# A change to a kernel

A Trainium2 kernel in Tile for eight cores. Each change is traced through the code before it is run; then its result is given, and at the end why.

## The reference

~~~python
import numpy as np
import jax
import jax.numpy as jnp
def _softmax(x, axis=-1):
    return jax.nn.softmax(x, axis=axis)
def _gelu(x):
    return jax.nn.gelu(x, approximate=True)
def _silu(x):
    return jax.nn.silu(x)
def _sigmoid(x):
    return jax.nn.sigmoid(x)
def _layernorm(x, axis=-1, eps=1e-05):
    m = jnp.mean(x, axis=axis, keepdims=True)
    v = jnp.var(x, axis=axis, keepdims=True)
    return (x - m) / jnp.sqrt(v + eps)
def _scatter_add(tgt, idx, src, axis=0):
    return tgt.at[idx].add(src)
def _segment_sum(src, seg, n):
    return jax.ops.segment_sum(src, seg, n)
kernel_name = 'mk_seq_postln_d1_jaxref_r8_2de4f1'
def setup_float32(seed: int=0):
    np.random.seed(seed)
    _w = jnp.asarray
    def _L0_attn_setup():
        import jax, jax.numpy as jnp
        import numpy as np
        B, S, D = (8, 512, 128)
        H, DK, DV, L = (8, 64, 64, 32)
        key = jax.random.key(0)
        ks = jax.random.split(key, 6)
        x = jax.random.normal(ks[0], (B, S, D), dtype=jnp.float32)
        sd = 1.0 / np.sqrt(D)
        Wq = jax.random.normal(ks[1], (D, H * DK), dtype=jnp.float32) * sd
        Wk = jax.random.normal(ks[2], (D, H * DK), dtype=jnp.float32) * sd
        Wv = jax.random.normal(ks[3], (D, H * DV), dtype=jnp.float32) * sd
        betas = jax.random.normal(ks[4], (1, H, 1, DV), dtype=jnp.float32)
        Wo = jax.random.normal(ks[5], (H * DV, D), dtype=jnp.float32) * (1.0 / np.sqrt(H * DV))
        return {'x': x, 'Wq': Wq, 'Wk': Wk, 'Wv': Wv, 'betas': betas, 'Wo': Wo}
    _L0_attn_in = _L0_attn_setup()
    def _L0_ffn_setup():
        import jax, jax.numpy as jnp
        import numpy as np
        B, S, H, F, E = (4, 256, 128, 512, 8)
        key = jax.random.key(0)
        ks = jax.random.split(key, 8)
        s = 1.0 / np.sqrt(H)
        sf = 1.0 / np.sqrt(F)
        return {'x': jax.random.normal(ks[0], (B, S, H), jnp.float32), 'wr': jax.random.uniform(ks[1], (H, E), jnp.float32, -s, s), 'br': jax.random.uniform(ks[2], (E,), jnp.float32, -s, s), 'w1': jax.random.uniform(ks[3], (E, H, F), jnp.float32, -s, s), 'b1': jax.random.uniform(ks[4], (E, F), jnp.float32, -s, s), 'w2': jax.random.uniform(ks[5], (E, F, H), jnp.float32, -sf, sf), 'b2': jax.random.uniform(ks[6], (E, H), jnp.float32, -sf, sf)}
    _L0_ffn_in = _L0_ffn_setup()
    _d = {'L0_attn_x': _L0_attn_in['x'], 'L0_attn_Wq': _L0_attn_in['Wq'], 'L0_attn_Wk': _L0_attn_in['Wk'], 'L0_attn_Wv': _L0_attn_in['Wv'], 'L0_attn_betas': _L0_attn_in['betas'], 'L0_attn_Wo': _L0_attn_in['Wo'], 'L0_ffn_wr': _L0_ffn_in['wr'], 'L0_ffn_br': _L0_ffn_in['br'], 'L0_ffn_w1': _L0_ffn_in['w1'], 'L0_ffn_b1': _L0_ffn_in['b1'], 'L0_ffn_w2': _L0_ffn_in['w2'], 'L0_ffn_b2': _L0_ffn_in['b2']}
    _x0 = _d['L0_attn_x']
    _d['L0_attn_x'] = jax.random.normal(jax.random.fold_in(jax.random.key(0), 1), (1, 2048, 128), dtype=_x0.dtype)
    del _x0
    return _d
def reference_float32(L0_attn_x, L0_attn_Wq, L0_attn_Wk, L0_attn_Wv, L0_attn_betas, L0_attn_Wo, L0_ffn_wr, L0_ffn_br, L0_ffn_w1, L0_ffn_b1, L0_ffn_w2, L0_ffn_b2):
    def _L0_attn_ref(x, Wq, Wk, Wv, betas, Wo):
        import jax, jax.numpy as jnp
        import numpy as np
        B, S, D = (8, 512, 128)
        H, DK, DV, L = (8, 64, 64, 32)
        b, s, d = x.shape
        n_seq = s // L
        xs = x.reshape(b, n_seq, L, d)
        def proj(W, dh):
            p = xs @ W
            return p.reshape(b, n_seq, L, H, dh).transpose(1, 0, 3, 2, 4)
        q = proj(Wq, DK)
        k = proj(Wk, DK)
        v = proj(Wv, DV)
        scale = 1.0 / np.sqrt(DK)
        gate = jax.nn.sigmoid(betas)
        mem0 = jnp.zeros((b, H, DK, DV), dtype=x.dtype)
        z0 = jnp.ones((b, H, DK, 1), dtype=x.dtype) / DK
        def step(carry, inp):
            mem, z = carry
            q_s, k_s, v_s = inp
            sq = jax.nn.elu(q_s) + 1.0
            att_mem = sq @ mem / (sq @ z)
            sk = jax.nn.elu(k_s) + 1.0
            mem = mem + jnp.einsum('bhlk,bhlv->bhkv', sk, v_s)
            z = z + sk.sum(axis=-2, keepdims=True).transpose(0, 1, 3, 2)
            att_dot = jax.nn.softmax(jnp.einsum('bhik,bhjk->bhij', q_s, k_s) * scale, axis=-1)
            att = att_dot @ v_s
            att = gate * att_mem + (1.0 - gate) * att
            return ((mem, z), att)
        _, outs = jax.lax.scan(step, (mem0, z0), (q, k, v))
        out = outs.transpose(1, 0, 3, 2, 4).reshape(b, s, H * DV)
        return out @ Wo
    def _L0_ffn_ref(x, wr, br, w1, b1, w2, b2):
        import jax, jax.numpy as jnp
        import numpy as np
        B, S, H, F, E = (4, 256, 128, 512, 8)
        scores = jnp.einsum('bsh,he->bse', x, wr) + br
        expert_id = jnp.argmax(scores, axis=-1)
        h = jnp.einsum('bsh,ehf->ebsf', x, w1) + b1[:, None, None, :]
        h = jax.nn.gelu(h, approximate=False)
        y = jnp.einsum('ebsf,efh->ebsh', h, w2) + b2[:, None, None, :]
        one_hot = jax.nn.one_hot(expert_id, E, dtype=x.dtype)
        out = jnp.einsum('ebsh,bse->bsh', y, one_hot)
        return out
    x = L0_attn_x
    x = _layernorm(x + _L0_attn_ref(x, L0_attn_Wq, L0_attn_Wk, L0_attn_Wv, L0_attn_betas, L0_attn_Wo), axis=-1)
    x = _layernorm(x + _L0_ffn_ref(x, L0_ffn_wr, L0_ffn_br, L0_ffn_w1, L0_ffn_b1, L0_ffn_w2, L0_ffn_b2), axis=-1)
    return x
_drawn_inputs = setup_float32
def setup_float32(seed=0):
    import zlib
    import numpy as np
    out = dict(_drawn_inputs(seed))
    spreads = {}
    factors = {'L0_ffn_b1': 3.144}
    for name, (base, spread) in spreads.items():
        noise = np.random.default_rng([zlib.crc32(name.encode()), seed]).standard_normal(out[name].shape)
        drawn = base * np.exp(spread * noise) if base else spread * noise
        out[name] = jnp.asarray(drawn.astype(out[name].dtype))
    for name, factor in factors.items():
        out[name] = (out[name] * factor).astype(out[name].dtype)
    return out
def setup_inputs():
    return {k: jnp.asarray(v).astype(jnp.bfloat16) for k, v in setup_float32(0).items()}
def reference(**inputs):
    out = reference_float32(**{k: v.astype(jnp.float32) for k, v in inputs.items()})
    return jax.tree.map(lambda v: v.astype(jnp.bfloat16), out)
~~~

## The kernel

This version passes the check below.

~~~python
import numpy as np
import ml_dtypes
import concourse.bass as bass
from concourse import mybir
BF = mybir.dt.bfloat16
F32 = mybir.dt.float32
U32 = mybir.dt.uint32
AF = mybir.ActivationFunctionType
ALU = mybir.AluOpType
AX = mybir.AxisListType
def input_shard_spec():
    return {"L0_attn_x": (None, ("core_a", "core_b", "hbm"), None)}
CAP = 64
def _consts():
    p = np.arange(128)
    ident = np.eye(128, dtype=np.float32)
    cen = np.concatenate([ident - 1.0 / 128.0, np.zeros((128, 8), np.float32), np.full((128, 4), 1.0 / 128.0, np.float32)], axis=1)
    p4 = 4.0 ** np.arange(8)
    slots = (128.0 + np.arange(64))[None, :] * p4[:, None]
    slots[:, CAP:] = -1.0
    stab = np.broadcast_to(slots.reshape(1, 512), (128, 512))
    small = np.broadcast_to(np.concatenate([np.arange(8.0), p4, np.full(16, 128.0)])[None, :], (128, 32))
    lower = np.where(p[:, None] < p[None, :], 1.0, 0.0)
    blk = np.where(np.arange(8)[:, None] == np.arange(512)[None, :] // 64, 1.0, 0.0)
    z0 = np.zeros((128, 4, 65), np.float32)
    z0[:, :, 64] = 1.0 / 64.0
    win = np.zeros((128, 15, 128), np.float32)
    win[:, 8:] = ident[:, None, :]
    bf = ml_dtypes.bfloat16
    misc = np.concatenate([cen, z0.reshape(128, 260), small, lower], axis=1)
    return misc.astype(bf), stab.astype(bf), blk.astype(bf), win.reshape(128, 1920).astype(bf)
def kernel(tc, ins, outs):
    nc = tc.nc
    x, out = ins["L0_attn_x"], outs[0]
    c_misc, c_k, c_blk, c_win = _consts()
    d_misc = nc.inline_tensor(c_misc, name="cst_misc")
    d_k = nc.inline_tensor(c_k, name="cst_k")
    d_blk = nc.inline_tensor(c_blk, name="cst_blk")
    d_win = nc.inline_tensor(c_win, name="cst_win")
    PE = nc.tensor
    V = nc.vector
    S = nc.scalar
    G = nc.gpsimd
    SY = nc.sync
    with tc.sbuf_pool(name="sb", bufs=1) as sb, tc.psum_pool(name="ps", bufs=1) as ps, tc.manual_schedule():
        PS = ps.tile([128, 4096], F32, offset=0, name="PS")
        def R(b, c0, n):
            return PS[:, b * 512 + c0:b * 512 + c0 + n]
        def RB(b, c0, n):
            return R(b, c0, n // 2).bitcast(BF)
        def R2(b, c0, n):
            return PS[:, b * 512:b * 512 + 1024].rearrange("p (r f) -> p r f", r=2)[:, :, c0:c0 + n]
        def T(shape, name, dt=BF):
            return sb.tile(shape, dt, name=name)
        def T2(shape, name, dt=BF):
            return [sb.tile(shape, dt, name=f"{name}{t}") for t in range(2)]
        xt = T([128, 2, 128], "xt")
        wq = T([128, 512], "wq")
        wk = T([128, 512], "wk")
        wv = T([128, 512], "wv")
        wo = T([128, 4, 128], "wo")
        bet = T([128, 4], "bet")
        wr = T([128, 8], "wr")
        brb = T([128, 8], "brb")
        w1 = T([128, 8, 512], "w1")
        w2 = T([128, 8, 512], "w2")
        b1p = T([128, 512], "b1p")
        b2p = T([128, 128], "b2p")
        idt = T([128, 128], "idt")
        misc = T([128, 560], "misc")
        stab = T([128, 512], "stab")
        blk = T([128, 512], "blk")
        dg = T([128, 8, 128], "dg")
        ident = idt[:]
        cen = misc[:, 0:128]
        cmat = misc[:, 0:136]
        z0 = misc[:, 140:400]
        iota = misc[:, 400:408]
        p4 = misc[:, 408:416]
        base = misc[:, 416:424]
        lower = misc[:, 432:560]
        SY.dma_start(out=xt[:], in_=x[0].rearrange("(t p) f -> p t f", p=128))
        S.dma_start(out=wk[:], in_=ins["L0_attn_Wk"][:, :])
        S.dma_start(out=wv[:], in_=ins["L0_attn_Wv"][:, :])
        SY.dma_start(out=wq[:], in_=ins["L0_attn_Wq"][:, :])
        SY.dma_start(out=bet[:], in_=ins["L0_attn_betas"][0, :, 0, :].rearrange("(c r) d -> (r d) c", r=2))
        SY.dma_start(out=wo[:], in_=ins["L0_attn_Wo"][:, :].rearrange("(c p) f -> p c f", p=128))
        SY.dma_start(out=wr[:], in_=ins["L0_ffn_wr"][:, :])
        SY.dma_start(out=misc[:], in_=d_misc[:, :])
        S.preload_act_table_set("natural_log_exp_and_others")
        inv = T([128, 128], "inv")
        zer = T([128, 260], "zer")
        vg = T2([128, 8, 65], "vg")
        V.memset(inv[:], 1.0 / 128.0)
        ones = T([128, 128], "ones")
        V.memset(ones[:], 1.0)
        V.memset(zer[:], 0.0)
        for t in range(2):
            V.memset(vg[t][:, :, 64:65], 1.0)
        G.memset(idt[:], 0.0)
        G.affine_select(out=idt[:], in_=idt[:], pattern=[[-1, 128]], compare_op=ALU.not_equal, fill=1.0, base=0, channel_multiplier=1)
        pid = G.partition_id()
        G.dma_start(out=dg[:].rearrange("p a b -> p (a b)"), in_=d_win[:, bass.ds(pid * 128, 1024)])
        G.memset(b1p[:], 0.0)
        G.memset(b2p[:], 0.0)
        G.memset(blk[:], 0.0)
        SY.dma_start(out=stab[:], in_=d_k[:, :])
        SY.dma_start(out=blk[0:8, :], in_=d_blk[:, :])
        SY.dma_start(out=brb[:], in_=ins["L0_ffn_br"][:].partition_broadcast(128))
        SY.dma_start(out=b1p[0:8, :], in_=ins["L0_ffn_b1"][:, :])
        SY.dma_start(out=b2p[0:8, :], in_=ins["L0_ffn_b2"][:, :])
        w1d = ins["L0_ffn_w1"][:, :, :].rearrange("e d f -> d e f")
        w2d = ins["L0_ffn_w2"][:, :, :].rearrange("e (p c) h -> p e (c h)", c=4)
        ones4 = ones[:].unsqueeze(1).to_broadcast([128, 4, 128])
        def fill(b, n):
            for _ in range(n):
                PE.matmul(R(b, 0, 512).rearrange("p (a f) -> p a f", a=4), inv[:], ones4, start=True, stop=True)
        def warm(b, c0, k):
            for _ in range(k):
                PE.matmul(R(b, c0, 252).rearrange("p (a f) -> p a f", a=2), inv[:], ones[:, 0:126].unsqueeze(1).to_broadcast([128, 2, 126]), start=False, stop=False, skip_group_check=True)
        def addone(b):
            PE.matmul(R(b, 0, 512).rearrange("p (a f) -> p a f", a=4), inv[:], ones4, start=True, stop=False, skip_group_check=True)
        TK = [slice(0, 128), slice(128, 256)]
        def f4(ap):
            return ap.rearrange("p (a f) -> p a f", a=4)
        fill(7, 2)
        addone(2)
        addone(3)
        for t in range(2):
            PE.transpose(RB(0, 64 * t, 128), xt[:, t, :], ident)
        xT = T([128, 256], "xT")
        V.tensor_copy(xT[:], RB(0, 0, 256))
        sk = T2([128, 512], "sk")
        ek = T2([128, 512], "ek")
        for t in range(2):
            PE.matmul(R(2 + t, 0, 512), xT[:, TK[t]], wk[:], start=False, stop=True, skip_group_check=True)
        for t in range(2):
            PE.matmul(R(4 + t, 0, 512), xT[:, TK[t]], wv[:], start=True, stop=True)
        def v3(t):
            return R(4 + t, 0, 512).rearrange("p (h d) -> p h d", h=8)
        for t in range(2):
            S.activation(ek[t][:], R(2 + t, 0, 512), AF.Exp, bias=-1.0)
            V.scalar_tensor_tensor(sk[t][:], ek[t][:], 1.0, R(2 + t, 0, 512), ALU.min, ALU.max)
        for t in range(2):
            S.activation(vg[t][:, :, 0:64], v3(t), AF.Copy)
        kT = T2([128, 4, 128], "kT")
        qT = T2([128, 4, 128], "qT")
        eq = T2([128, 4, 128], "eq")
        sqT = T2([128, 4, 128], "sqT")
        def proj_k(t):
            for pr in range(4):
                PE.matmul(R(1, pr * 128, 128), wk[:, pr * 128:pr * 128 + 128], xT[:, TK[t]], start=True, stop=True)
        def proj_q(t):
            addone(t)
            for pr in range(4):
                PE.matmul(R(t, pr * 128, 128), wq[:, pr * 128:pr * 128 + 128], xT[:, TK[t]], start=False, stop=(pr == 3), skip_group_check=True)
        def copy_k(t):
            if t == 0:
                V.tensor_copy(kT[t][:], f4(R(1, 0, 512)))
            else:
                S.activation(kT[t][:], f4(R(1, 0, 512)), AF.Copy)
        def copy_q(t):
            S.activation(qT[t][:], f4(R(t, 0, 512)), AF.Copy, bias=-1.0)
        def exp_q(t):
            S.activation(eq[t][:], f4(R(t, 0, 512)), AF.Exp, bias=-1.0)
        def sq(t):
            V.scalar_tensor_tensor(sqT[t][:], eq[t][:], 1.0, f4(R(t, 0, 512)), ALU.min, ALU.max)
        proj_k(0)
        proj_q(0)
        copy_k(0)
        copy_q(0)
        exp_q(0)
        gt2 = T([128, 2, 4], "gt2", F32)
        gate = gt2[:, 0]
        gat1 = gt2[:, 1]
        clo = T([128, 8], "clo")
        woT = T([128, 4, 128], "woT")
        wof = T([128, 4, 128], "wof", F32)
        wsm = T([128, 4, 9], "wsm", F32)
        woat = T([128, 2, 4, 136], "woat")
        wolt = T([128, 2, 4, 8], "wolt")
        grt = T([128, 2, 4, 8], "grt", F32)
        woa = [woat[:, 0], woat[:, 1]]
        wol = [wolt[:, 0], wolt[:, 1]]
        def gates():
            S.activation(gate, bet[:], AF.Exp, scale=-1.0)
        def gates2(i):
            if i == 0:
                V.tensor_scalar(gate, gate, 1.0, None, ALU.add)
            elif i == 1:
                V.reciprocal(gate, gate)
            else:
                V.tensor_scalar(gat1, gate, -1.0, 1.0, ALU.mult, ALU.add)
        def wo_tr():
            for c in range(4):
                PE.transpose(RB(7, 64 * c, 128), wo[:, c, :], ident)
        def wr_mm():
            PE.matmul(R(6, 260, 8), cen, wr[:], start=True, stop=True)
        def wr_hi():
            V.tensor_copy(misc[:, 128:136], R(6, 260, 8))
        def wr_lo():
            V.tensor_tensor(clo[:], R(6, 260, 8), misc[:, 128:136], ALU.subtract)
        def wo_copy():
            S.activation(woT[:], RB(7, 0, 512).rearrange("p (a f) -> p a f", a=4), AF.Copy)
        def wo_mul():
            for c in range(4):
                o = R(6, 272 + c * 16, 9)
                PE.matmul(o, woT[:, c, :], misc[:, 128:137], start=True, stop=False, skip_group_check=True)
                PE.matmul(o[:, 0:8], woT[:, c, :], clo[:], start=False, stop=True, skip_group_check=True)
        def wo_f():
            S.activation(wsm[:], R(6, 272, 64).rearrange("p (a f) -> p a f", a=4)[:, :, 0:9], AF.Copy)
        def wo_gate():
            G.tensor_tensor(wof[:], wo[:], wsm[:, :, 8:9].to_broadcast([128, 4, 128]), ALU.subtract)
            G.tensor_tensor(woa[1][:, :, 0:128], wof[:], gat1.unsqueeze(2).to_broadcast([128, 4, 128]), ALU.mult)
            for k in range(2):
                G.tensor_tensor(grt[:, k], wsm[:, :, 0:8], gt2[:, k].unsqueeze(2).to_broadcast([128, 4, 8]), ALU.mult)
            G.tensor_copy(woat[:, :, :, 128:136], grt[:])
            G.tensor_tensor(wolt[:], grt[:], woat[:, :, :, 128:136], ALU.subtract)
            G.tensor_tensor(woa[0][:, :, 0:128], wof[:], gate.unsqueeze(2).to_broadcast([128, 4, 128]), ALU.mult)
        def hs(h):
            return slice(64 * (h % 2), 64 * (h % 2) + 64)
        def tot():
            for h in range(8):
                f = 65 * (h // 2)
                for t in range(2):
                    PE.matmul(R(6, f, 65)[hs(h), :], sk[t][:, h * 64:h * 64 + 64], vg[t][:, h, :], start=(t == 0), stop=(t == 1))
        def tot0():
            for h in range(8):
                PE.matmul(R(7, 65 * (h // 2), 65)[hs(h), :], sk[0][:, h * 64:h * 64 + 64], vg[0][:, h, :], start=True, stop=True)
        tb = T2([128, 130], "tb")
        t0b = T([128, 4, 65], "t0b")
        every = T2([128, 8, 130], "every")
        fin = T2([128, 128], "fin")
        allo = T2([64, 8, 2, 128], "allo")
        def scores(t):
            for pr in range(4):
                for s in range(4):
                    for par in range(2):
                        r = slice(64 * par, 64 * par + 64)
                        q0 = slice(32 * s, 32 * s + 32)
                        PE.matmul(R(4 + par, 128 * t + 32 * pr, 32)[q0, :], qT[t][r, pr, q0], kT[t][r, pr, q0], start=True, stop=True)
        stb = T2([128, 4, 3, 65], "stb")
        sbk = ((2, 3), (0, 1))
        def states(t, half):
            for s in (3, 2, 1):
                for h in range(4 * half, 4 * half + 4):
                    pr = h // 2
                    PE.matmul(R(sbk[t][pr // 2], 195 * (pr % 2) + 65 * (s - 1), 65)[hs(h), :], sk[t][0:32 * s, h * 64:h * 64 + 64], vg[t][0:32 * s, h, :], start=True, stop=True)
        def copy_states(t, half, e):
            o = stb[t][:, 2 * half:2 * half + 2].rearrange("p a s f -> p (a s f)")
            i = R(sbk[t][half], 0, 390)
            if e == "A":
                S.activation(o, i, AF.Copy)
            else:
                V.tensor_copy(o, i)
        mx = T2([128, 2, 4], "mx", F32)
        sd = T2([128, 2, 4, 32], "sd", F32)
        P = T2([128, 2, 4, 32], "P")
        Pn = T2([128, 2, 4, 32], "Pn")
        PT = T2([128, 2, 4, 32], "PT")
        sm = T2([128, 2, 4], "sm", F32)
        def sm_max(t):
            v = R2(4, 128 * t, 128).rearrange("p r (a k) -> p r a k", a=4)
            V.tensor_reduce(mx[t][:], v, AX.X, ALU.max)
        def sm_sub(t):
            v = R2(4, 128 * t, 128).rearrange("p r (a k) -> p r a k", a=4)
            V.tensor_tensor(sd[t][:], v, mx[t][:].unsqueeze(3).to_broadcast([128, 2, 4, 32]), ALU.subtract)
        def sm_exp(t):
            S.activation(P[t][:], sd[t][:], AF.Exp, scale=0.125)
        def sm_sum(t):
            V.tensor_reduce(sm[t][:], P[t][:], AX.X, ALU.add)
        def sm_rec(t):
            V.reciprocal(sm[t][:], sm[t][:])
        def sm_mul(t, e):
            e.tensor_tensor(Pn[t][:], P[t][:], sm[t][:].unsqueeze(3).to_broadcast([128, 2, 4, 32]), ALU.mult)
        def sm_tr(t):
            V.transpose(PT[t][:].rearrange("p r a k -> p (r a k)"), Pn[t][:].rearrange("p r a k -> p (r a k)"))
        asT = T2([128, 4, 4, 32], "asT")
        abk = ((2, 3, 4, 5), (2, 3, 4, 5))
        def seg_att(t):
            for h in range(8):
                for s in range(4):
                    r = slice(32 * s, 32 * s + 32)
                    PE.matmul(R(abk[t][s], 32 * (h // 2), 32)[hs(h), :], vg[t][r, h, 0:64], PT[t][r, h % 2, h // 2, :], start=True, stop=True)
        def copy_as(t, s0, n, e):
            b = abk[t][s0]
            i = PS[:, b * 512:(b + n) * 512].rearrange("p (s f) -> p s f", s=n)[:, :, 0:128]
            o, i = asT[t][:, :, s0:s0 + n].rearrange("p c s q -> p s c q"), i.rearrange("p s (c q) -> p s c q", c=4)
            if e == "A":
                S.activation(o, i, AF.Copy)
            else:
                V.tensor_copy(o, i)
        nbk = ((2, 3), (6, 7))
        def nv(t, par, c0=0, n=260):
            return R(nbk[t][par], c0, n)
        def nv2(t):
            b0, b1 = nbk[t]
            v = PS[:].rearrange("p (b f) -> p b f", b=8)[:, b0:b1 + 1:b1 - b0, 0:260]
            return v.rearrange("p r (a k) -> p r a k", a=4)
        def mem_first(t):
            for par in range(2):
                r = slice(64 * par, 64 * par + 64)
                if t == 0:
                    PE.matmul(nv(t, par)[0:32, :], sqT[t][r, 0, 0:32], zer[r, :], start=True, stop=False, skip_group_check=True)
                else:
                    for pr in range(4):
                        PE.matmul(nv(t, par, 65 * pr, 65), sqT[t][r, pr, :], t0b[r, pr, :], start=(pr == 0), stop=False, skip_group_check=True)
        def mem_local(t, i):
            for pr in (2 * i, 2 * i + 1):
                for s in (1, 2, 3):
                    for par in range(2):
                        r = slice(64 * par, 64 * par + 64)
                        q0 = slice(32 * s, 32 * s + 32)
                        PE.matmul(nv(t, par, 65 * pr, 65)[q0, :], sqT[t][r, pr, q0], stb[t][r, pr, s - 1, :], start=(t == 0 and pr == 0), stop=False, skip_group_check=True)
        mp = T2([128, 2, 65], "mp")
        mbk = (6, 7)
        def copy_mp(i):
            o, p = mp[i][:].rearrange("p a f -> p (a f)"), R(mbk[i], 260 * i, 130)
            if i == 0:
                V.tensor_tensor(o, p, z0[:, 0:130], ALU.add)
            else:
                S.activation(o, p, AF.Copy)
        def prior(i):
            o = R(mbk[i], 260 * i, 130)
            for r8 in range(8):
                PE.matmul(o, dg[:, 7 - r8, :], every[i][:, r8, :], start=(r8 == 0), stop=(i == 0 and r8 == 7))
            if i == 1:
                PE.matmul(o, ident, z0[:, 0:130], start=False, stop=True)
        def mem_prior(t, i):
            for pr in (2 * i, 2 * i + 1):
                for par in range(2):
                    r = slice(64 * par, 64 * par + 64)
                    PE.matmul(nv(t, par, 65 * pr, 65), sqT[t][r, pr, :], mp[i][r, pr % 2, :], start=False, stop=(pr == 3), skip_group_check=True)
        att = T2([128, 4, 2, 64], "att")
        rm = T2([128, 2, 4], "rm", F32)
        am = T2([128, 4, 128], "am")
        jk = T2([128, 128], "jk")
        var = T2([128, 1], "var", F32)
        rstd = T2([128, 1], "rstd", F32)
        lg = T2([128, 8], "lg", F32)
        x1 = T2([128, 128], "x1")
        m8 = T2([128, 8], "m8", F32)
        i8 = T2([128, 8], "i8", U32)
        D = T2([128, 512], "D")
        DT = T2([128, 4, 128], "DT")
        oh = T2([128, 8], "oh")
        ow = T2([128, 8], "ow")
        junk = T2([128, 8], "junk", F32)
        slot = T2([128, 1], "slot", F32)
        xm = T([128, 8, 64], "xm")
        def att_rec(t):
            v = nv2(t)
            V.reciprocal(rm[t][:], v[:, :, :, 64])
        def att_mul(t):
            v = nv2(t)
            V.tensor_tensor(att[t][:].rearrange("p a r d -> p r a d"), v[:, :, :, 0:64], rm[t][:].unsqueeze(3).to_broadcast([128, 2, 4, 64]), ALU.mult)
        def rp(t):
            return R(1 if t == 0 else 6, 0, 136)
        def proj_x(t):
            r = rp(t)
            PE.matmul(r, xT[:, TK[t]], cmat, start=True, stop=False, skip_group_check=True)
            PE.matmul(r[:, 128:136], xT[:, TK[t]], clo[:], start=False, stop=False, skip_group_check=True)
        def proj_w(t, k, last):
            for c in range(4):
                a = asT[t][:, c].rearrange("p s q -> p (s q)") if k == 1 else am[t][:, c, :]
                PE.matmul(rp(t), a, woa[k][:, c, :], start=False, stop=False, skip_group_check=True)
                PE.matmul(rp(t)[:, 128:136], a, wol[k][:, c, :], start=False, stop=(last and c == 3), skip_group_check=True)
        def abank(t, c):
            return (0, 64 * c) if t == 0 else ((0, 7)[c // 2], 64 * (c % 2))
        def att_tr(t):
            for c in range(4):
                PE.transpose(RB(*abank(t, c), 128), att[t][:, c].rearrange("p b d -> p (b d)"), ident)
        def copy_am(t, i, n, e):
            o, p = am[t][:, i:i + n], RB(*abank(t, i), 128 * n).rearrange("p (a f) -> p a f", a=n)
            if e == "A":
                S.activation(o, p, AF.Copy)
            else:
                V.tensor_copy(o, p)
        def n1_sq(t):
            S.activation(jk[t][:], rp(t)[:, 0:128], AF.Square, scale=float(128 ** -0.5), accum_out=var[t][:])
        def n1_rs(t):
            S.activation(var[t][:], var[t][:], AF.Ln, bias=1e-5)
            S.activation(rstd[t][:], var[t][:], AF.Exp, scale=-0.5)
        def n1_x(t):
            S.activation(x1[t][:], rp(t)[:, 0:128], AF.Copy, scale=rstd[t][:])
        def rd_lg(t):
            V.scalar_tensor_tensor(lg[t][:], rp(t)[:, 128:136], rstd[t][:, 0:1], brb[:], ALU.mult, ALU.add)
        def rd_max(t):
            V.max(m8[t][:], lg[t][:])
        def rd_idx(t):
            V.max_index(i8[t][:], m8[t][:], lg[t][:])
        def rd_oh(t):
            V.tensor_tensor(oh[t][:], iota, i8[t][:, 0:1].to_broadcast([128, 8]), ALU.is_equal)
        def rd_ow(t):
            V.tensor_tensor(ow[t][:], oh[t][:], p4, ALU.mult)
        def rank(t):
            o = R(7, 256 + 8 * t, 8)
            PE.matmul(o, ident, base, start=True, stop=False, skip_group_check=True)
            if t == 1:
                PE.matmul(o, ones[:], oh[0][:], start=False, stop=False, skip_group_check=True)
            PE.matmul(o, lower, oh[t][:], start=False, stop=True, skip_group_check=True)
        def rd_slot(t):
            V.scalar_tensor_tensor(junk[t][:], ow[t][:], 1.0, R(7, 256 + 8 * t, 8), ALU.mult, ALU.mult, accum_out=slot[t][:])
        def rd_D(t, sl, c0=0, n=512):
            V.tensor_scalar(D[t][:, c0:c0 + n], stab[:, c0:c0 + n], sl[t][:, 0:1], None, ALU.is_equal)
        def count():
            for t in range(2):
                PE.matmul(R(7, 272, 8), ones[:], oh[t][:], start=(t == 0), stop=(t == 1), skip_group_check=True)
        flag = T([1, 1], "flag", mybir.dt.int32)
        def overflow():
            V.tensor_reduce(flag[:], R(7, 272, 8)[0:1, :], AX.X, ALU.max)
        def load_flag():
            return nc.values_load(flag[:], engines=(mybir.EngineType.PE, mybir.EngineType.DVE, mybir.EngineType.Activation), min_val=0, max_val=256)
        def route(t):
            for i in range(2):
                PE.matmul(R(4 + i, 0, 256), x1[t][:], D[t][:, 256 * i:256 * i + 256], start=(t == 0), stop=(t == 1), skip_group_check=True)
        def copy_xm(i, e):
            o, p = xm[:, 4 * i:4 * i + 4, :].rearrange("p a f -> p (a f)"), R(4 + i, 0, 256)
            if e == "A":
                S.activation(o, p, AF.Copy)
            else:
                V.tensor_copy(o, p)
        def d_tr(t):
            for c in range(4):
                PE.transpose(RB(6, 256 * t + 64 * c, 128), D[t][:, 128 * c:128 * c + 128], ident)
        def copy_DT(t):
            V.tensor_copy(DT[t][:], f4(RB(6, 256 * t, 512)))
        w1v = w1[:].rearrange("p e (f c) -> p e c f", c=4)
        b1v = b1p[:].rearrange("p (f c) -> p c f", c=4)
        w2v = w2[:].rearrange("p e (c h) -> p e c h", c=4)
        g = T([128, 4, 512], "g")
        hbk = (2, 3, 1, 0)
        def up_b(fc):
            PE.matmul(R(hbk[fc], 0, 512), b1v[:, fc, :], blk[:], start=True, stop=False, skip_group_check=True)
        def up(fc):
            for e in range(8):
                PE.matmul(R(hbk[fc], 64 * e, 64), w1v[:, e, fc, :], xm[:, e, :], start=False, stop=(e == 7), skip_group_check=True)
        def gelu(fc):
            S.activation(g[:, fc, :], R(hbk[fc], 0, 512), AF.Gelu)
        def yv(pr):
            return R(4 + pr // 2, 128 * (pr % 2), 128)
        def down_b():
            for pr in range(4):
                PE.matmul(yv(pr), blk[:, 128 * pr:128 * pr + 128], b2p[:], start=(pr % 2 == 0), stop=False, skip_group_check=True)
        def down(fc):
            for e in range(8):
                PE.matmul(yv(e // 2)[hs(e), :], g[:, fc, 64 * e:64 * e + 64], w2v[:, e, fc, :], start=False, stop=(fc == 3), skip_group_check=True)
        ym = T([128, 4, 128], "ym")
        def copy_y(i, e):
            o, p = ym[:, 2 * i:2 * i + 2, :].rearrange("p a f -> p (a f)"), R(4 + i, 0, 256)
            if e == "A":
                S.activation(o, p, AF.Copy)
            else:
                V.tensor_copy(o, p)
        def rs(t):
            return R(7 if t == 0 else hbk[0], 0, 128)
        def res(t):
            PE.matmul(rs(t), ident, x1[t][:], start=True, stop=False, skip_group_check=True)
        def unsort(t, i):
            for c in (2 * i, 2 * i + 1):
                PE.matmul(rs(t), DT[t][:, c, :], ym[:, c, :], start=False, stop=(c == 3), skip_group_check=True)
        pw = T2([128, 1], "pw", F32)
        slk = T2([128, 1], "slk", F32)
        okk = T2([128, 1], "okk", F32)
        xmk = T([128, 8, 64], "xmk")
        Dk = T2([128, 512], "Dk")
        DTk = T2([128, 4, 128], "DTk")
        gk = T([128, 512], "gk")
        ymk = T([128, 4, 128], "ymk")
        def extra(k):
            for t in range(2):
                V.scalar_tensor_tensor(junk[t][:], oh[t][:], 1.0, p4, ALU.mult, ALU.mult, accum_out=pw[t][:])
                V.scalar_tensor_tensor(slk[t][:], pw[t][:], float(-CAP * k), slot[t][:], ALU.mult, ALU.add)
                V.scalar_tensor_tensor(okk[t][:], pw[t][:], 128.0, slk[t][:], ALU.mult, ALU.is_le)
                V.tensor_tensor(slk[t][:], slk[t][:], okk[t][:], ALU.mult)
                V.tensor_scalar(Dk[t][:], stab[:], slk[t][:, 0:1], None, ALU.is_equal)
                PE.matmul(R(3, 0, 512), x1[t][:], Dk[t][:], start=(t == 0), stop=(t == 1), skip_group_check=True)
                for c in range(4):
                    PE.transpose(RB(6, 256 * t + 64 * c, 128), Dk[t][:, 128 * c:128 * c + 128], ident)
            S.activation(xmk[:].rearrange("p a f -> p (a f)"), R(3, 0, 512), AF.Copy)
            for t in range(2):
                V.tensor_copy(DTk[t][:], f4(RB(6, 256 * t, 512)))
            for pr in range(4):
                PE.matmul(R(3, 128 * pr, 128), blk[:, 128 * pr:128 * pr + 128], b2p[:], start=(pr == 0), stop=False, skip_group_check=True)
            for fc in range(4):
                b = fc % 2
                PE.matmul(R(b, 0, 512), b1v[:, fc, :], blk[:], start=True, stop=False, skip_group_check=True)
                for e in range(8):
                    PE.matmul(R(b, 64 * e, 64), w1v[:, e, fc, :], xmk[:, e, :], start=False, stop=(e == 7), skip_group_check=True)
                S.activation(gk[:], R(b, 0, 512), AF.Gelu)
                for e in range(8):
                    PE.matmul(R(3, 128 * (e // 2), 128)[hs(e), :], gk[:, 64 * e:64 * e + 64], w2v[:, e, fc, :], start=False, stop=(fc == 3), skip_group_check=True)
            V.tensor_copy(ymk[:].rearrange("p a f -> p (a f)"), R(3, 0, 512))
            for t in range(2):
                for c in range(4):
                    PE.matmul(rs(t), DTk[t][:, c, :], ymk[:, c, :], start=False, stop=False, skip_group_check=True)
        st6 = T2([128, 6], "st6", F32)
        mv = T2([128, 2], "mv", F32)
        lv = T2([128, 1], "lv", F32)
        r2 = T2([128, 1], "r2", F32)
        def n2_bn(t):
            V.bn_stats(st6[t][:], rs(t))
        def n2_ag(t):
            V.bn_aggr(mv[t][:], st6[t][:])
        def extras(flagv, k=1):
            if k < 256 // CAP:
                with tc.If(flagv > CAP * k, preferred_fallthrough_block=False):
                    S.preload_act_table_set("gelu_and_others")
                    extra(k)
                    extras(flagv, k + 1)
                    if k == 1:
                        n2_bn(0)
                    S.preload_act_table_set("natural_log_exp_and_others")
        def n2_ln(t):
            S.activation(lv[t][:], mv[t][:, 1:2], AF.Ln, bias=1e-5)
        def n2_ex(t):
            S.activation(r2[t][:], lv[t][:], AF.Exp, scale=-0.5)
        def n2_out(t):
            V.tensor_scalar(fin[t][:], rs(t), mv[t][:, 0:1], r2[t][:, 0:1], ALU.subtract, ALU.mult)
        with tc.collective(replica_groups=[list(range(8))], shared_outs=[every[0][:], every[1][:], allo[0][:], allo[1][:]], sems=4) as cc:
            def gather(t):
                inc = cc.remote_dma_broadcast_einops(allo[t][:], fin[t][:], remote_sem=cc.sems[2 + t], repeat="R (p u) f -> S p R u f", sizes={"u": 2})
                cc.wait_inc(cc.sems[2 + t], inc, acquire=[allo[t][:]])
            def store(t):
                SY.dma_start(out=out[0].rearrange("(r t p u) f -> p t r (u f)", r=8, t=2, p=64)[:, t], in_=allo[t][:].rearrange("p r u f -> p r (u f)"))
            wo_tr()
            gates()
            tot()
            for i in range(2):
                tbi = V.tensor_copy(tb[i][:], R(6, 130 * i, 130))
                inc = cc.remote_dma_broadcast_einops(every[i][:], tb[i][:], remote_sem=cc.sems[i], repeat="R p f -> S p R f")
                cc.wait_inc(cc.sems[i], inc, acquire=[every[i][:]])
            for di in (SY.dma_start(out=w1[:, 0:4], in_=w1d[:, 0:4]),
                       SY.dma_start(out=w1[:, 4:8], in_=w1d[:, 4:8]),
                       SY.dma_start(out=w2[:, 0:4], in_=w2d[:, 0:4]),
                       SY.dma_start(out=w2[:, 4:8], in_=w2d[:, 4:8])):
                tc.add_manual_dep(di.ins, tbi.ins.name, mybir.DependencyInfo(mybir.DependencyClass.Sync, mybir.DependencyReason.DATA), reason="after exchange")
            proj_k(1)
            scores(0)
            sm_max(0)
            wr_mm()
            states(0, 0)
            wr_hi()
            states(0, 1)
            wo_copy()
            sm_sub(0)
            tot0()
            copy_k(1)
            wr_lo()
            gates2(0)
            sm_exp(0)
            sq(0)
            wo_mul()
            copy_states(0, 0, "A")
            proj_q(1)
            wo_f()
            copy_states(0, 1, "A")
            gates2(1)
            sm_sum(0)
            gates2(2)
            wo_gate()
            sm_rec(0)
            prior(0)
            S.activation(t0b[:], f4(R(7, 0, 260)), AF.Copy)
            exp_q(1)
            prior(1)
            copy_q(1)
            sm_mul(0, V)
            copy_mp(0)
            mem_first(0)
            mem_local(0, 0)
            mem_local(0, 1)
            mem_prior(0, 0)
            copy_mp(1)
            sm_tr(0)
            mem_prior(0, 1)
            scores(1)
            sq(1)
            sm_max(1)
            states(1, 0)
            copy_states(1, 0, "A")
            states(1, 1)
            att_rec(0)
            sm_sub(1)
            sm_exp(1)
            copy_states(1, 1, "A")
            att_mul(0)
            sm_sum(1)
            sm_rec(1)
            sm_mul(1, V)
            mem_first(1)
            mem_local(1, 0)
            warm(5, 260, 1)
            seg_att(0)
            copy_as(0, 0, 4, "A")
            mem_local(1, 1)
            mem_prior(1, 0)
            mem_prior(1, 1)
            att_tr(0)
            copy_am(0, 0, 4, "A")
            att_rec(1)
            sm_tr(1)
            att_mul(1)
            proj_x(0)
            proj_w(0, 1, False)
            seg_att(1)
            proj_w(0, 0, True)
            copy_as(1, 0, 2, "A")
            copy_as(1, 2, 2, "V")
            n1_sq(0)
            proj_x(1)
            att_tr(1)
            copy_am(1, 2, 2, "V")
            copy_am(1, 0, 2, "A")
            proj_w(1, 1, False)
            warm(5, 260, 1)
            n1_rs(0)
            rd_lg(0)
            rd_max(0)
            proj_w(1, 0, True)
            rd_idx(0)
            rd_oh(0)
            n1_sq(1)
            n1_rs(1)
            n1_x(0)
            up_b(0)
            up_b(1)
            rank(0)
            up_b(3)
            up_b(2)
            rd_ow(0)
            rd_lg(1)
            rd_slot(0)
            n1_x(1)
            S.preload_act_table_set("gelu_and_others")
            rd_max(1)
            rd_idx(1)
            rd_oh(1)
            rank(1)
            rd_ow(1)
            rd_D(0, slot, 0, 256)
            rd_slot(1)
            rd_D(0, slot, 256, 256)
            route(0)
            rd_D(1, slot)
            route(1)
            copy_xm(0, "A")
            copy_xm(1, "V")
            count()
            d_tr(0)
            d_tr(1)
            res(0)
            overflow()
            up(0)
            gelu(0)
            down_b()
            for fc in range(1, 4):
                up(fc)
                gelu(fc)
            copy_DT(0)
            copy_DT(1)
            flagv = load_flag()
            res(1)
            for fc in range(4):
                down(fc)
            copy_y(0, "A")
            S.preload_act_table_set("natural_log_exp_and_others")
            copy_y(1, "V")
            unsort(0, 0)
            unsort(0, 1)
            unsort(1, 0)
            unsort(1, 1)
            n2_bn(0)
            extras(flagv)
            n2_bn(1)
            n2_ag(0)
            n2_ag(1)
            n2_ln(0)
            n2_ln(1)
            n2_ex(0)
            n2_ex(1)
            n2_out(0)
            gather(0)
            n2_out(1)
            gather(1)
            store(0)
            store(1)
~~~

## The check

Each version is built for the chip and then run in the instruction-level simulator with its race detector on. The run must end, and the outputs must be finite and agree with the reference within bounds. A version can fail by a data race, a semaphore race, a deadlock, NaN or inf, wrong values, a read of memory that it has not written, or a refusal by the build. The simulator fills memory that was never written with NaN and refuses most reads of bytes that still belong to an earlier tile. Tile gives a tile its slot at its first write; tiles of one tag take their slots in the order in which the code first writes them, while other ready work may be reordered; a deadlock over slots is found when the kernel is built.

## Change 1, to the kernel above

~~~diff
--- before.py
+++ after.py
@@ -92,6 +92,8 @@
         zer = T([128, 260], "zer")
         vg = T2([128, 8, 65], "vg")
         V.memset(inv[:], 1.0 / 128.0)
+        onef = T([128, 4], "onef", F32)
+        G.memset(onef[:], -1.0)
         ones = T([128, 128], "ones")
         V.memset(ones[:], 1.0)
         V.memset(zer[:], 0.0)
@@ -184,13 +186,10 @@
         wol = [wolt[:, 0], wolt[:, 1]]
         def gates():
             S.activation(gate, bet[:], AF.Exp, scale=-1.0)
-        def gates2(i):
-            if i == 0:
-                V.tensor_scalar(gate, gate, 1.0, None, ALU.add)
-            elif i == 1:
-                V.reciprocal(gate, gate)
-            else:
-                V.tensor_scalar(gat1, gate, -1.0, 1.0, ALU.mult, ALU.add)
+        def gates2():
+            G.tensor_scalar(gate, gate, 1.0, None, ALU.add)
+            G.tensor_tensor(gate, gate, onef[:], ALU.pow)
+            G.tensor_scalar(gat1, gate, -1.0, 1.0, ALU.mult, ALU.add)
         def wo_tr():
             for c in range(4):
                 PE.transpose(RB(7, 64 * c, 128), wo[:, c, :], ident)
@@ -226,7 +225,7 @@
                     PE.matmul(R(6, f, 65)[hs(h), :], sk[t][:, h * 64:h * 64 + 64], vg[t][:, h, :], start=(t == 0), stop=(t == 1))
         def tot0():
             for h in range(8):
-                PE.matmul(R(7, 65 * (h // 2), 65)[hs(h), :], sk[0][:, h * 64:h * 64 + 64], vg[0][:, h, :], start=True, stop=True)
+                PE.matmul(R(7, 130 + 65 * (h // 2), 65)[hs(h), :], sk[0][:, h * 64:h * 64 + 64], vg[0][:, h, :], start=True, stop=True)
         tb = T2([128, 130], "tb")
         t0b = T([128, 4, 65], "t0b")
         every = T2([128, 8, 130], "every")
@@ -276,7 +275,7 @@
         def sm_tr(t):
             V.transpose(PT[t][:].rearrange("p r a k -> p (r a k)"), Pn[t][:].rearrange("p r a k -> p (r a k)"))
         asT = T2([128, 4, 4, 32], "asT")
-        abk = ((2, 3, 4, 5), (2, 3, 4, 5))
+        abk = ((4, 5, 0, 1), (4, 5, 0, 1))
         def seg_att(t):
             for h in range(8):
                 for s in range(4):
@@ -313,15 +312,15 @@
                         q0 = slice(32 * s, 32 * s + 32)
                         PE.matmul(nv(t, par, 65 * pr, 65)[q0, :], sqT[t][r, pr, q0], stb[t][r, pr, s - 1, :], start=(t == 0 and pr == 0), stop=False, skip_group_check=True)
         mp = T2([128, 2, 65], "mp")
-        mbk = (6, 7)
+        mbk = (7, 6)
         def copy_mp(i):
-            o, p = mp[i][:].rearrange("p a f -> p (a f)"), R(mbk[i], 260 * i, 130)
+            o, p = mp[i][:].rearrange("p a f -> p (a f)"), R(mbk[i], 0, 130)
             if i == 0:
                 V.tensor_tensor(o, p, z0[:, 0:130], ALU.add)
             else:
                 S.activation(o, p, AF.Copy)
         def prior(i):
-            o = R(mbk[i], 260 * i, 130)
+            o = R(mbk[i], 0, 130)
             for r8 in range(8):
                 PE.matmul(o, dg[:, 7 - r8, :], every[i][:, r8, :], start=(r8 == 0), stop=(i == 0 and r8 == 7))
             if i == 1:
@@ -355,7 +354,7 @@
             v = nv2(t)
             V.tensor_tensor(att[t][:].rearrange("p a r d -> p r a d"), v[:, :, :, 0:64], rm[t][:].unsqueeze(3).to_broadcast([128, 2, 4, 64]), ALU.mult)
         def rp(t):
-            return R(1 if t == 0 else 6, 0, 136)
+            return R(3 if t == 0 else 6, 0, 136)
         def proj_x(t):
             r = rp(t)
             PE.matmul(r, xT[:, TK[t]], cmat, start=True, stop=False, skip_group_check=True)
@@ -366,7 +365,7 @@
                 PE.matmul(rp(t), a, woa[k][:, c, :], start=False, stop=False, skip_group_check=True)
                 PE.matmul(rp(t)[:, 128:136], a, wol[k][:, c, :], start=False, stop=(last and c == 3), skip_group_check=True)
         def abank(t, c):
-            return (0, 64 * c) if t == 0 else ((0, 7)[c // 2], 64 * (c % 2))
+            return (2, 64 * c) if t == 0 else ((2, 7)[c // 2], 64 * (c % 2))
         def att_tr(t):
             for c in range(4):
                 PE.transpose(RB(*abank(t, c), 128), att[t][:, c].rearrange("p b d -> p (b d)"), ident)
@@ -429,7 +428,7 @@
         b1v = b1p[:].rearrange("p (f c) -> p c f", c=4)
         w2v = w2[:].rearrange("p e (c h) -> p e c h", c=4)
         g = T([128, 4, 512], "g")
-        hbk = (2, 3, 1, 0)
+        hbk = (2, 1, 0, 3)
         def up_b(fc):
             PE.matmul(R(hbk[fc], 0, 512), b1v[:, fc, :], blk[:], start=True, stop=False, skip_group_check=True)
         def up(fc):
@@ -535,89 +534,87 @@
                        SY.dma_start(out=w2[:, 0:4], in_=w2d[:, 0:4]),
                        SY.dma_start(out=w2[:, 4:8], in_=w2d[:, 4:8])):
                 tc.add_manual_dep(di.ins, tbi.ins.name, mybir.DependencyInfo(mybir.DependencyClass.Sync, mybir.DependencyReason.DATA), reason="after exchange")
+            gates2()
+            copy_k(1)
+            wo_copy()
             proj_k(1)
             scores(0)
             sm_max(0)
             wr_mm()
             states(0, 0)
             wr_hi()
-            states(0, 1)
-            wo_copy()
             sm_sub(0)
-            tot0()
-            copy_k(1)
+            proj_q(1)
             wr_lo()
-            gates2(0)
             sm_exp(0)
             sq(0)
+            copy_q(1)
+            prior(0)
+            sm_sum(0)
             wo_mul()
             copy_states(0, 0, "A")
-            proj_q(1)
             wo_f()
-            copy_states(0, 1, "A")
-            gates2(1)
-            sm_sum(0)
-            gates2(2)
+            scores(1)
+            exp_q(1)
+            copy_mp(0)
+            sm_rec(0)
+            sm_mul(0, G)
             wo_gate()
-            sm_rec(0)
-            prior(0)
-            S.activation(t0b[:], f4(R(7, 0, 260)), AF.Copy)
-            exp_q(1)
             prior(1)
-            copy_q(1)
-            sm_mul(0, V)
-            copy_mp(0)
+            sm_max(1)
+            states(0, 1)
+            copy_mp(1)
+            sm_sub(1)
             mem_first(0)
             mem_local(0, 0)
+            mem_prior(0, 0)
+            sm_exp(1)
+            copy_states(0, 1, "A")
+            tot0()
+            sq(1)
+            S.activation(t0b[:], f4(R(7, 130, 260)), AF.Copy)
+            states(1, 0)
+            sm_sum(1)
             mem_local(0, 1)
-            mem_prior(0, 0)
-            copy_mp(1)
+            mem_prior(0, 1)
+            copy_states(1, 0, "A")
             sm_tr(0)
-            mem_prior(0, 1)
-            scores(1)
-            sq(1)
-            sm_max(1)
-            states(1, 0)
-            copy_states(1, 0, "A")
             states(1, 1)
-            att_rec(0)
-            sm_sub(1)
-            sm_exp(1)
-            copy_states(1, 1, "A")
-            att_mul(0)
-            sm_sum(1)
             sm_rec(1)
             sm_mul(1, V)
+            copy_states(1, 1, "A")
+            att_rec(0)
+            sm_tr(1)
             mem_first(1)
             mem_local(1, 0)
-            warm(5, 260, 1)
-            seg_att(0)
-            copy_as(0, 0, 4, "A")
+            att_mul(0)
+            warm(5, 260, 2)
             mem_local(1, 1)
             mem_prior(1, 0)
             mem_prior(1, 1)
+            seg_att(0)
+            copy_as(0, 2, 2, "A")
+            copy_as(0, 0, 2, "A")
+            att_rec(1)
+            att_mul(1)
             att_tr(0)
+            proj_x(0)
             copy_am(0, 0, 4, "A")
-            att_rec(1)
-            sm_tr(1)
-            att_mul(1)
-            proj_x(0)
             proj_w(0, 1, False)
             seg_att(1)
+            att_tr(1)
             proj_w(0, 0, True)
             copy_as(1, 0, 2, "A")
             copy_as(1, 2, 2, "V")
+            copy_am(1, 0, 2, "A")
+            copy_am(1, 2, 2, "V")
             n1_sq(0)
             proj_x(1)
-            att_tr(1)
-            copy_am(1, 2, 2, "V")
-            copy_am(1, 0, 2, "A")
             proj_w(1, 1, False)
-            warm(5, 260, 1)
+            proj_w(1, 0, True)
             n1_rs(0)
             rd_lg(0)
             rd_max(0)
-            proj_w(1, 0, True)
             rd_idx(0)
             rd_oh(0)
             n1_sq(1)
~~~

### Trace

1. The diff in order.
 - `onef` [128,4] F32, set to -1.0 by `G.memset`.
 - `gates2` moves from V to G, with `ALU.pow` by `onef` in place of a reciprocal.
 - `tot0` writes bank 7 columns 130..389 instead of 0..259.
 - `abk` becomes banks (4,5,0,1).
 - `mbk` becomes (7,6), at column 0.
 - `rp(0)` moves from bank 1 to bank 3.
 - `abank` moves from bank 0 to bank 2.
 - `hbk` becomes (2,1,0,3).
 - The call list is reordered: `gates2`, `copy_k(1)` and `wo_copy` go to the front; `proj_q`, `prior`, `scores(1)`, `states`, `copy_states`, `tot0`, the t0b copy, `seg_att`, `att_tr` and `proj_w` move.

2. `gates2`. Is `onef` written before it is read? `G.memset(onef[:], -1.0)` is on the same queue much earlier, and Tile adds a semaphore for the read after write. `gate` holds exp(-beta) from `gates()`, an earlier S call. Then 1+exp(-beta), raised to -1, is the sigmoid, and `gat1` is 1 minus it. All operands are SBUF, so the Trainium skill's bar on PSUM for this engine is not touched. `wo_gate`, the reader, comes later. This closes by value. Nothing printed shows whether the builder accepts `pow` there.

3. Bank 7 at the new columns. `wo_tr` fills words 0..255 of bank 7 and `wo_copy` reads them, now ahead of `prior(0)`, which writes 0..129. `copy_mp(0)` reads those before `tot0` writes 130..389, and `R(7, 130, 260)` is read into `t0b` before `mem_first(1)` writes bank 7. The columns and order agree.

4. Bank 6. `prior(1)` writes 0..129 with start=True on its first matmul. The `tb` copies read 0..259 earlier; `wr_hi`, `wr_lo` and `wo_f` read within 260..335 earlier. `copy_mp(1)` precedes `mem_first(1)`. Closed.

5. The moved `copy_k(1)`. Who writes what it reads? Its body for t=1 is `S.activation(kT[t][:], f4(R(1, 0, 512)), AF.Copy)`. Writers of bank 1:
 - `proj_k(0)`: four matmuls at columns 0, 128, 256, 384 with `xT[:, TK[0]]`.
 - `copy_k(0)` reads them into `kT[0]`.
 - `proj_q(0)` uses `R(t, ...)` with t=0, so bank 0.
 - Then `gates2()`, `copy_k(1)`, `wo_copy()`, `proj_k(1)`.
 So at `copy_k(1)` bank 1 still holds the keys of tokens 0..127. Dependencies are recorded from the traced order, so `proj_k(1)` waits for that read (write after read), not the reverse.

6. Does anything later repair `kT[1]`? The later `copy_k(1)` line is among the removed ones. `proj_k(1)` fills bank 1 with the right keys, then `proj_q(1)` calls `addone(1)`, start=True over all 512 columns of bank 1. The right keys are never read. `scores(1)` then takes `qT[1][r, pr, q0]` against `kT[1][r, pr, q0]`: for s=0 queries of tokens 128..159 meet keys of tokens 0..31; for s=3 tokens 224..255 meet keys of 96..127. The softmax is well formed and finite, but the weights belong to another segment. They are applied to `vg[1]`, the right values. Half of each core's tokens get a wrong local attention, weighted by 1 - gate, so the layer norm, the routing and the output all move.

7. `copy_states(0,1)`, also moved. `states(0,1)` writes `sbk[0][1]`, bank 3, columns 0..389. Calls after it: `copy_mp(1)`, `sm_sub(1)`, `mem_first(0)`, `mem_local(0,0)`, `mem_prior(0,0)`, `sm_exp(1)`, and only then `copy_states(0,1,"A")`. With `nbk[0]` = (2,3), `mem_first(0)` at par=1 writes zeros into bank 3, partitions 0..31, columns 0..259. `mem_local(0,0)` at par=1 writes bank 3, partitions 32..127, columns 0..129, first with start=True, and `mem_prior(0,0)` adds to columns 0..129 on all partitions. So the copy of `R(3, 0, 390)` picks up memory numerators in place of part of the states of head pairs 2 and 3. Columns 130..389 keep state values on partitions 32..127, columns 260..389 on all of them. `mem_local(0,1)` reads that damaged `stb[0]` for pr=2 and 3. A second wrong value, in tile 0.

8. Could step 7 be a race or unwritten read instead? All three are in traced order on the same bank. Tile tracks same-bank pairs of engines, so the copy waits for TensorE. Every word in 0..389 has been written by `states` over both 64-partition halves. Finite but wrong is the result. A damaged denominator could land near zero in `att_rec`, so inf is conceivable, though it would need exact zero.

9. `copy_states(0,0)` reads bank 2 before `mem_first(0)`; `copy_states(1,0)` and `(1,1)` read banks 0 and 1 before `seg_att(0)` writes them. `states(1,0)` writes bank 0 after `sq(0)`, `states(1,1)` writes bank 1 after `sq(1)`. Closed.

10. `seg_att` and `copy_as`. The slice for s0=0, n=2 covers banks 4,5; for s0=2 banks 0,1. Both tiles use two-bank copies, so the old four-bank run is gone consistently. `sm_sub(1)` has read banks 4,5 beforehand. `warm(5, 260, 2)` touches columns 260..511, which no later reader takes before a start=True.

11. `rp(0)` in bank 3 and `att_tr(0)` in bank 2 follow `att_mul(0)`, the last reader of `nv2(0)`. `att_tr(1)` reuses bank 2 after `copy_am(0)` and bank 7 after `att_mul(1)`. `up_b(3)`, bank 3, follows `rd_lg(0)` and `n1_x(0)`. `rs(1)` is bank 2, free after `gelu(0)`. `extra` uses 3, 0, 1 and 6, free by then.

12. `sm_mul(0, G)` has SBUF operands only, and `sm_tr(0)` comes after it in code. Closed.

13. Weighing: step 5 is certain on every schedule, since the order is fixed by the trace and the tracker preserves it. Step 7 is certain as well. Neither leaves a race or a wait cycle. A build objection to `pow` is only possible. The forecast is a run that ends with finite outputs far from the reference.

Verdict before the run: it gives wrong values (chance of passing: 4 in 100).

### Result

The version gave wrong values.

~~~text
AssertionError: relative error 1.388241e-01 > 2e-2
assert 0.13882410620226363 < 0.02
~~~

## Trying a fix

Steps 5 to 7 found the faults: `copy_k(1)` ahead of `proj_k(1)`, and `copy_states(0, 1, "A")` behind `mem_first(0)`. Both give finite wrong data, as the relative error 1.388241e-01 against 2e-2 shows. Each copy must sit between its bank's producer and the next writer.

~~~diff
--- before.py
+++ after.py
@@ -536,7 +536,7 @@
                 tc.add_manual_dep(di.ins, tbi.ins.name, mybir.DependencyInfo(mybir.DependencyClass.Sync, mybir.DependencyReason.DATA), reason="after exchange")
             gates2()
-            copy_k(1)
             wo_copy()
             proj_k(1)
+            copy_k(1)
             scores(0)
             sm_max(0)
@@ -566,9 +566,9 @@
             copy_mp(1)
             sm_sub(1)
+            copy_states(0, 1, "A")
             mem_first(0)
             mem_local(0, 0)
             mem_prior(0, 0)
             sm_exp(1)
-            copy_states(0, 1, "A")
             tot0()
             sq(1)
~~~

`kT[1]` now takes bank 1 after `proj_k(1)` and before `proj_q(1)`; the second half of `stb[0]` takes bank 3 after `states(0, 1)` and before `mem_first(0)`. No tile or bank changes, and neither copy waits for later work. The other moved banks, 0, 2, 4, 5, 6 and 7, keep their readers ahead of their next writers. The remaining risk is a hidden numerical fault, such as in `pow`, which looks small. Chance of passing: 91 in 100.

The patched version passed the check.

The run confirms that the two moves together bring the result within bounds, not on a chip; neither was run alone. The patch cures both faults. It gives up the change's early place for `copy_k(1)` and late place for `copy_states(0, 1, "A")`, on which `mem_first(0)` now waits; directly after `states(0, 1)` would also serve. "as the relative error 1.388241e-01 against 2e-2 shows" overstates: one number cannot show both faults.

## Why change 1 failed

The deciding rule is program order: each read takes whatever the last earlier write in program order left. Tile draws its dependencies from that order and its semaphores preserve it, so no race is reported. Before the change, `copy_k(1)` followed `proj_k(1)`, and `copy_states(0, 1, "A")` preceded `mem_first(0)`. How much of the error belongs to each fault is not run. A chip following the same order would compute the same wrong data.

The trace in hindsight. The forecast was right. Step 5 decided it, by listing the writers of bank 1 ahead of the moved `copy_k(1)`, with step 6, which showed that nothing refills `kT[1]`. Step 7 found a second real fault, and its columns recount: pairs 2 and 3 occupy 0..194 and 195..389 of bank 3, while the two 65-column sums of `mem_local(0, 0)` and `mem_prior(0, 0)`, each 64 numerator columns and a denominator, cover 0..129. Pair 3 therefore takes no sums, only the zeros of `mem_first(0)`, in columns 195..259 on partitions 0..31.

The patched version has neither fault. The failing run settles the doubt of step 2 about the builder, since the kernel built and ran with `ALU.pow` on that engine; the patched version keeps `pow` and agrees with the reference within the bound. It also settles the doubt of step 8, since the check reported a relative error and no inf.

To carry over. When calls are reordered over reused PSUM banks, list for each copy whose place among the bank's writers has changed the last writer, in program order, of the columns and partitions that it reads, and check that it is the intended producer. A write to other columns or partitions of the bank leaves those values as they are.
